# A change to a kernel

A Trainium2 kernel in Tile. Each change is traced through the code before it is run; then its result is given, and at the end why.

## The inputs

From the reference program:

~~~python
kernel_name = 'mk_seq_preln_d1_jaxref_r4_85541d'
_drawn_inputs = setup_inputs
def setup_inputs(seed: int=0):
    np.random.seed(seed)
    _w = jnp.asarray
    def _L0_attn_setup():
        import jax, jax.numpy as jnp
        import numpy as np
        B, T, D, H = (64, 128, 256, 256)
        key = jax.random.key(seed)
        k1, k2, k3 = jax.random.split(key, 3)
        scale = 0.02
        return {'x': jax.random.normal(k1, (B, T, D), dtype=jnp.float32), 'Wi': jax.random.normal(k2, (H, D), dtype=jnp.float32) * scale, 'bi': jnp.zeros((H,), dtype=jnp.float32), 'Wh': jax.random.normal(k3, (H, H), dtype=jnp.float32) * scale, 'bh': jnp.zeros((H,), dtype=jnp.float32)}
    _L0_attn_in = _L0_attn_setup()
    def _L0_ffn_setup():
        import jax, jax.numpy as jnp
        import numpy as np
        B, T, D = (4, 512, 256)
        H, DH, E, SEL = (8, 64, 5, 2)
        def _topk_mask(logits, k):
            _, idx = jax.lax.top_k(logits, k)
            return jnp.sum(jax.nn.one_hot(idx, logits.shape[-1], dtype=logits.dtype), axis=-2)
        key = jax.random.key(seed)
        ks = jax.random.split(key, 7)
        s = 0.02
        x = jax.random.normal(ks[0], (B, T, D), dtype=jnp.float32)
        Wq = jax.random.normal(ks[1], (D, H * DH), dtype=jnp.float32) * s
        Wk = jax.random.normal(ks[2], (D, H * DH), dtype=jnp.float32) * s
        Ws = jax.random.normal(ks[3], (D, H * E), dtype=jnp.float32) * s
        Wd = jax.random.normal(ks[4], (D, H * E), dtype=jnp.float32) * s
        Wv = jax.random.normal(ks[5], (E, D, DH), dtype=jnp.float32) * s
        Wo = jax.random.normal(ks[6], (E, DH, D), dtype=jnp.float32) * s
        return {'x': x, 'Wq': Wq, 'Wk': Wk, 'Ws': Ws, 'Wd': Wd, 'Wv': Wv, 'Wo': Wo}
    _L0_ffn_in = _L0_ffn_setup()
    _d = {'L0_attn_x': _L0_attn_in['x'], 'L0_attn_Wi': _L0_attn_in['Wi'], 'L0_attn_bi': _L0_attn_in['bi'], 'L0_attn_Wh': _L0_attn_in['Wh'], 'L0_attn_bh': _L0_attn_in['bh'], 'L0_ffn_Wq': _L0_ffn_in['Wq'], 'L0_ffn_Wk': _L0_ffn_in['Wk'], 'L0_ffn_Ws': _L0_ffn_in['Ws'], 'L0_ffn_Wd': _L0_ffn_in['Wd'], 'L0_ffn_Wv': _L0_ffn_in['Wv'], 'L0_ffn_Wo': _L0_ffn_in['Wo']}
    _x0 = _d['L0_attn_x']
    _d['L0_attn_x'] = jax.random.normal(jax.random.fold_in(jax.random.key(seed), 1), (2, 2048, 256), dtype=_x0.dtype)
    del _x0
    return _d
def setup_inputs(seed=0):
    import zlib
    import numpy as np
    out = dict(_drawn_inputs(seed))
    spreads = {'L0_attn_bi': (0.0, 0.1), 'L0_attn_bh': (0.0, 0.1)}
    factors = {'L0_ffn_Wq': 8.0,
     'L0_ffn_Wk': 8.0,
     'L0_ffn_Ws': 7.448,
     'L0_ffn_Wd': 5.795,
     'L0_ffn_Wv': 2.752,
     'L0_ffn_Wo': 2.773}
    for name, (base, spread) in spreads.items():
        noise = np.random.default_rng([zlib.crc32(name.encode()), seed]).standard_normal(out[name].shape)
        drawn = base * np.exp(spread * noise) if base else spread * noise
        out[name] = jnp.asarray(drawn.astype(out[name].dtype))
    for name, factor in factors.items():
        out[name] = (out[name] * factor).astype(out[name].dtype)
    return out
~~~

## The kernel

This version passes the check below. Parts that the changes do not touch are left out, as marked.

~~~python
from contextlib import ExitStack
import concourse.bass as bass
import concourse.tile as tile
from concourse import mybir
from concourse.masks import make_identity
from concourse._compat import with_exitstack
F32 = mybir.dt.float32
I32 = mybir.dt.int32
AF = mybir.ActivationFunctionType
ALU = mybir.AluOpType
AX = mybir.AxisListType
P = 128
EPS = 1e-5
PSUM = bass.MemoryType.PSUM
@with_exitstack
def rnn_then_switchhead_kernel(
# ... lines 17 to 28 left out
    Wo: bass.AP,
    out: bass.AP,
):
    nc = tc.nc
    B, T, D = x.shape
    E, _, DH = Wv.shape
    H = Wq.shape[1] // DH
    KC = D // P
    NCH = T // P
    NP = H // 2
    QB = 512
    NQ = T // QB
    QS = QB // P
    ED = E * DH
    HE = H * E
    SCALE = float(DH) ** -0.5
    const = ctx.enter_context(tc.tile_pool(name="const", bufs=1))
    keep = ctx.enter_context(tc.tile_pool(name="keep", bufs=1))
    rw = ctx.enter_context(ExitStack())
    rconst = rw.enter_context(tc.tile_pool(name="rconst", bufs=1))
    xt = []
    for c in range(NCH):
        t = rconst.tile([P, B, D], F32, tag=f"x{c}", name=f"x{c}")
# ... lines 52 to 58 stand in the diff
            out=xt[c], in_=x.rearrange("b (n s) d -> s n b d", s=NCH)[c]
        )
    load_x(0)
    wi = rconst.tile([P, KC, D], F32, name="wi")
    wh = rconst.tile([P, KC, D], F32, name="wh")
    bias = rconst.tile([P, 2, KC], F32, name="bias")
    bsum = rconst.tile([P, KC], F32, name="bsum")
    nc.scalar.dma_start(out=wi, in_=WiT.rearrange("(c p) h -> p c h", p=P))
    nc.scalar.dma_start(out=wh, in_=WhT.rearrange("(c p) h -> p c h", p=P))
    with nc.allow_non_contiguous_dma(reason="two columns of biases"):
        nc.scalar.dma_start(out=bias[:, 0, :], in_=bi.rearrange("(c p) -> p c", p=P))
        nc.scalar.dma_start(out=bias[:, 1, :], in_=bh.rearrange("(c p) -> p c", p=P))
    ident = const.tile([P, P], F32, name="ident")
# ... lines 72 to 94 stand in the diff
    nc.vector.memset(unit, 1.0)
    den_low = const.tile([P, B * H * NQ], F32, name="den_low")
    xT_of = [keep.tile([P, KC, T], F32, name=f"xT{b}") for b in range(B)]
    gates_of = [keep.tile([P, NCH, 2 * HE], F32, name=f"gates{b}") for b in range(B)]
    gl_of = {}
    def new_logits(b, k):
        gl_of[b, k] = keep.tile([P, NCH // 2, 2 * HE], F32, tag=f"gl{k}", name=f"gl{b}_{k}")
    def stats(dst, src):
        nc.vector.bn_stats(dst[0], src)
        nc.vector.bn_aggr(dst[1], dst[0])
    def roots(pool, var, n, nm):
        got = {}
        def begin():
            v = pool.tile([P, n], F32, tag="rt_v", name=f"v{nm}")
            nc.vector.tensor_scalar(v, var, EPS, None, ALU.add)
            half = pool.tile([P, n], I32, tag="rt_i", name=f"i{nm}")
            nc.vector.tensor_scalar(half, v.bitcast(I32), 1, None, ALU.logical_shift_right)
            y = pool.tile([P, n], I32, tag="rt_y", name=f"y{nm}")
            nc.vector.tensor_scalar(y, half, -1.0, float(0x5F3759DF), ALU.mult, ALU.add)
            got["v"], got["y"] = v, y.bitcast(F32)
        def better(k):
            v, y = got["v"], got["y"]
            a = pool.tile([P, n], F32, tag="rt_a", name=f"a{nm}_{k}")
# ... lines 118 to 135 left out
    HN = NCH // 2
# ... lines 137 to 139 left out
    def choose(pool, scratch, b, c0, nm):
        G = 8 * 2 * H
        got = {}
        def pair(d):
            if d == 1:
                got[0] = pool.tile([P, G, E], F32, tag="rank", bufs=1, name=f"rank{nm}")
            rank = got[0]
            if d == 1:
                nc.scalar.copy(rank, base.unsqueeze(1).to_broadcast([P, G, E]))
            g = gl_of[b, c0 // HN].rearrange("p c (g e) -> p (c g) e", e=E)
            w = E - d
            above = scratch([P, G, w], f"ge{nm}_{d}")
            nc.vector.tensor_tensor(above, g[:, :, 0:w], g[:, :, d:], ALU.is_ge)
            nc.vector.tensor_tensor(rank[:, :, d:], rank[:, :, d:], above, ALU.add)
            nc.vector.tensor_tensor(rank[:, :, 0:w], rank[:, :, 0:w], above, ALU.subtract)
        def settle():
            sg = scratch([P, 8, HE], f"sg{nm}")
            nc.scalar.activation(sg, gl_of[b, c0 // HN][:, :, 0:HE], AF.Sigmoid)
            gt = gates_of[b][:, c0 : c0 + 8, :]
            nc.vector.tensor_scalar(
                gt.rearrange("p c (g e) -> p (c g) e", e=E), got[0], 1.5, None, ALU.is_lt
            )
            nc.vector.tensor_tensor(gt[:, :, 0:HE], gt[:, :, 0:HE], sg, ALU.mult)
        return [lambda d=d: pair(d) for d in range(1, E)] + [settle]
    TOL = 4 * 2.0**-23
    S0 = 2
    apart = const.tile([P, 1], F32, name="apart")
    IN = [(0, 2), (2, 2), (4, 4), (8, 4), (12, 4)]
    OUT = [(0, 8), (8, 4), (12, 4)]
    with tc.tile_pool(name="prep", bufs=2) as pp, tc.tile_pool(
        name="lna", bufs=2
    ) as lnp, tc.tile_pool(name="step", bufs=2) as sp, tc.tile_pool(
        name="ps_f", bufs=2, space=PSUM
    ) as ps_f, tc.tile_pool(name="ps_h", bufs=1, space=PSUM) as ps_h, tc.manual_schedule():
# ... lines 174 to 183 left out
                st = lnp.tile([P, 6], F32, tag="st", name=f"sta{c}_{b}")
# ... lines 185 to 191 left out
            nb = lnp.tile([P, n * B], F32, tag="nb", name=f"nba{g}")
# ... lines 193 to 197 left out
            xn = pp.tile([P, B, D], F32, tag="xn", bufs=3, name=f"xn{c}")
# ... lines 199 to 220 left out
            tp = ps_f.tile([P, KC, B, P], F32, tag="tp", name=f"tpa{c}")
# ... lines 222 to 286 left out
        mv2 = lnp.tile([P, NCH, 2], F32, tag="mv2", bufs=1, name="mv2")
        root_of = {}
        def residual(c):
            tp = ps_f.tile([P, B, KC, P], F32, tag="tp", name=f"tpb{c}")
# ... lines 291 to 297 left out
            st = lnp.tile([P, 6], F32, tag="st2", name=f"stb{c}")
            stats((st, mv2[:, c, :]), xt[c][:, 0, :])
            g = group_out[c]
            c0, n = OUT[g]
# ... lines 302 to 307 left out
            nb = lnp.tile([P, n], F32, tag="nb2", name=f"nbb{g}")
            offset(nb, m[:, :, 0], got["y"])
            root_of[g] = (got["y"], nb)
        def norm(c):
            g = group_out[c]
            r, nb = root_of[g]
            k = c - OUT[g][0]
            xn = pp.tile([P, D], F32, tag="xn2", bufs=4, name=f"xn2_{c}")
# ... lines 316 to 324 left out
        def turn(c):
            xn = made.pop(("n", c))
            tp = ps_f.tile([P, KC, P], F32, tag="px", name=f"tpc{c}")
# ... lines 328 to 330 left out
        def logits(c):
            if c % HN == 0:
                new_logits(0, c // HN)
            pg = ps_h.tile([P, 2 * HE], F32, tag="pg", name=f"pg{c}")
# ... lines 335 to 343 left out
        def compare():
# ... lines 345 to 347 left out
            good = sp.tile([P, KC, B, NS], F32, tag="good", bufs=1, name="good")
            nc.vector.tensor_scalar(good, off, TOL, None, ALU.is_le)
            nc.vector.scalar_tensor_tensor(good, off, -TOL, good, ALU.is_ge, ALU.mult)
            count = sp.tile([P, 1], F32, tag="count", bufs=1, name="count")
            nc.vector.tensor_reduce(
                count, good.rearrange("p c b n -> p (c b n)"), AX.X, ALU.add
            )
            nc.vector.tensor_scalar(apart, count, float(N) - 0.5, None, ALU.is_lt)
        jobs = {}
        for c in range(NCH):
            k = 9 + c // 2 if c < 8 else max(OUT[group_out[c]][0] + OUT[group_out[c]][1] + 1, 9 + c // 2)
            k += (c % 2) if c >= 12 else 0
            jobs.setdefault(k, []).append((norm, c))
            jobs.setdefault(k + 1, []).append((turn, c))
            jobs.setdefault(k + 2, []).append((logits, c))
        for k in range(max(jobs) + 1):
            if k < S:
                step_b(k)
            if 1 <= k <= S:
                residual(k - 1)
            for f, c in jobs.get(k, []):
# ... lines 369 to 399 stand in the diff
            for g in range(4):
                o, d0 = g // 2, h * DH + g % 2 * R
                nc.tensor.matmul(
                    pk[g * R : (g + 1) * R],
                    lhsT=wk[:, kc, d0 : d0 + R],
                    rhs=xc[:, kc, c0 // 2 : (c0 + HC) // 2, o, :],
                    start=kc == 0,
                    stop=kc == KC - 1,
                    tile_position=(0, g * R),
                )
# ... lines 410 to 416 stand in the diff
                nc.tensor.matmul(
                    pq[g * R : (g + 1) * R, :],
                    lhsT=wq[:, kc, d0 : d0 + R],
                    rhs=xT_of[b][:, kc, n * QB : (n + 1) * QB],
                    start=kc == 0,
                    stop=kc == KC - 1,
                    tile_position=(0, g * R),
                )
        q = ap.tile([P, QB], F32, tag="q", name=f"q{i}_{part}")
        qs = ap.tile([P, QB], F32, tag="qs", name=f"qs{i}_{part}")
        nc.scalar.mul(q, pq, -SCALE)
        nc.sync.dma_start(out=qs[0:DH, :], in_=q[DH:P, :])
# ... lines 429 to 465 stand in the diff
        pr = xq_of.pop(("p", i, part))
        nc.vector.tensor_reduce(v_of[i][:, 4 * part : 4 * part + 4, :], pr, AX.X, ALU.add)
# ... lines 468 to 474 stand in the diff
                nc.tensor.matmul(
                    ss[g * R : (g + 1) * R, o, :],
                    lhsT=k_of[i][half, c, g * R : (g + 1) * R],
                    rhs=q_of[i, n][o][half, :],
                    start=True,
                    stop=True,
                    tile_position=(o * DH, g * R),
                )
        return ss
    def stage(t, ss):
        u, c = t // HC, t % HC
        if c == 0:
            part_of[u] = ap.tile([P, HC], F32, tag="part", name=f"part{u}")
        p = ap.tile([P, 2, QB], F32, tag="p", bufs=RING, name=f"p{t}")
        nc.vector.tensor_scalar(
            p, ss, 1.0, None, ALU.mult, ALU.min, accum_out=part_of[u][:, c : c + 1]
        )
        ring[t] = p
        if c == HC - 1:
# ... lines 494 to 517 stand in the diff
        if c == 0:
            o_of[u] = ps_o.tile([P, QH], F32, tag="o", name=f"o{u}")
        for o in range(2):
            for g in range(2):
                nc.tensor.matmul(
                    o_of[u][g * DH : (g + 1) * DH, :],
                    lhsT=v_of[i][:, 2 * c + o, :],
                    rhs=ring[t][:, o, g * QH : (g + 1) * QH],
                    start=c == 0 and o == 0,
                    stop=c == HC - 1 and o == 1,
# ... lines 528 to 752 stand in the diff
    with tc.If(flag > 0):
        with tc.tile_pool(name="fr", bufs=1) as fr, tc.tile_pool(
            name="f2", bufs=2
        ) as f2, tc.tile_pool(name="ps_x", bufs=2, space=PSUM) as ps_x:
            def bank(shape, nm):
                return ps_x.tile(shape, F32, tag="x", name=nm)
            wia = fr.tile([P, KC, D], F32, name="wia")
            wha = fr.tile([P, KC, D], F32, name="wha")
            ba = fr.tile([P, 2, KC], F32, name="ba")
# ... lines 762 to 764 left out
            with nc.allow_non_contiguous_dma(reason="two columns of biases"):
                nc.sync.dma_start(out=ba[:, 0, :], in_=bi.rearrange("(c p) -> p c", p=P))
                nc.sync.dma_start(out=ba[:, 1, :], in_=bh.rearrange("(c p) -> p c", p=P))
            nc.vector.tensor_tensor(bs, ba[:, 0, :], ba[:, 1, :], ALU.add)
# ... lines 769 to 772 left out
            def rows_of(c, nm):
                xa = f2.tile([P, B, D], F32, tag="xa", name=f"xa{nm}{c}")
                nc.sync.dma_start(out=xa, in_=x.rearrange("b (n s) d -> s n b d", s=NCH)[c])
                return xa
            def normal(xa, nm):
                mv = f2.tile([P, B, 2], F32, tag="mva", name=f"mv{nm}")
                for b in range(B):
                    st = f2.tile([P, 6], F32, tag="sta", name=f"st{nm}_{b}")
# ... lines 781 to 784 left out
                xn = f2.tile([P, B, D], F32, tag="xna", name=f"xn{nm}")
# ... lines 786 to 795 left out
            for c in range(NCH):
                xn = normal(rows_of(c, "p"), f"fa{c}")
                tp = bank([P, KC, B, P], f"tpf{c}")
# ... lines 799 to 836 left out
            for k in range(2):
                for b in range(B):
                    new_logits(b, k)
                    for c in range(k * HN, (k + 1) * HN):
# ... lines 841 to 844 left out
                        tp = bank([P, KC, P], f"tpg{b}_{c}")
# ... lines 846 to 852 left out
                        st = f2.tile([P, 6], F32, tag="stb", name=f"stg{b}_{c}")
# ... lines 854 to 857 left out
                        xn = f2.tile([P, D], F32, tag="xnb", name=f"xng{b}_{c}")
                        nc.vector.tensor_scalar(
                            xn, xa, mv[:, 0, 0:1], got["y"], ALU.subtract, ALU.mult
                        )
                        tq = bank([P, KC, P], f"tph{b}_{c}")
                        for kc in range(KC):
                            nc.tensor.transpose(
                                tq[:, kc, :], xn[:, kc * P : (kc + 1) * P], ident
                            )
                        nc.vector.tensor_copy(xT_of[b][:, :, c * P : (c + 1) * P], tq)
                        pg = bank([P, 2 * HE], f"pgf{b}_{c}")
                        pv = bank([P, E, DH], f"pvf{b}_{c}")
                        for kc in range(KC):
                            nc.tensor.matmul(
                                pg,
                                lhsT=xT_of[b][:, kc, c * P : (c + 1) * P],
                                rhs=wsd[:, kc, :],
                                start=kc == 0,
                                stop=kc == KC - 1,
                            )
                        for kc in range(KC):
# ... lines 879 to 885 stand in the diff
                        nc.scalar.copy(gl_of[b, k][:, c % HN, :], pg)
                        xe = f2.tile([P, DH, E], F32, tag="xe", name=f"xe{b}_{c}")
                        nc.scalar.copy(xe, pv.rearrange("p e k -> p k e"))
                        nc.sync.dma_start(out=xvd[b, c // 4][:, c % 4], in_=xe)
                    for f in choose(f2, bank, b, k * HN, f"f{b}_{k}"):
                        f()
        with tc.tile_pool(name="rows", bufs=1) as rows, tc.tile_pool(
            name="row2", bufs=2
        ) as row2, tc.tile_pool(name="ps_a", bufs=1, space=PSUM) as ps_a, tc.tile_pool(
            name="ps_b", bufs=2, space=PSUM
        ) as ps_b:
            for b in range(B):
                nc.sync.dma_start(out=gd[:, :, b, :], in_=gates_of[b])
                ya = rows.tile([P, NCH, E, DH], F32, tag="ya", name=f"ya{b}")
                nc.vector.memset(ya, 0.0)
                with tc.For_i(0, H, 1) as h:
                    wqk = rows.tile([P, 2, KC, DH], F32, tag="wqk", name=f"wqk{b}")
                    gv = rows.tile([P, NCH, E], F32, tag="gv", name=f"gv{b}")
                    gm = rows.tile([P, NCH, E], F32, tag="gm", name=f"gm{b}")
                    for j, W in enumerate((Wq, Wk)):
# ... lines 906 to 925 left out
                    for j, f in enumerate((SCALE, 1.0)):
                        for n in range(NQ):
                            pj = ps_b.tile([DH, QB], F32, tag="pj", name=f"pj{b}_{j}_{n}")
# ... lines 929 to 937 left out
                    for c in range(NCH):
# ... lines 939 to 956 left out
                        for j in range(NCH):
                            pt = ps_b.tile([P, P], F32, tag="pj", name=f"pt{b}_{c}_{j}")
                            nc.tensor.transpose(pt, ea[:, j * P : (j + 1) * P], ident)
                            eT = row2.tile([P, P], F32, tag="eT", name=f"eT{b}_{c}_{j}")
                            nc.scalar.copy(eT, pt)
                            nc.tensor.matmul(
# ... lines 963 to 966 left out
                                stop=j == NCH - 1,
                            )
                        ra = row2.tile([P, 1], F32, tag="ra", name=f"ra{b}_{c}")
                        nc.vector.reciprocal(ra, da)
                        mra = row2.tile([P, E], F32, tag="mra", name=f"mra{b}_{c}")
                        nc.vector.tensor_scalar(mra, gm[:, c, :], ra, None, ALU.mult)
                        pra = row2.tile([P, E, DH], F32, tag="pra", name=f"pra{b}_{c}")
                        nc.vector.tensor_tensor(
                            pra,
                            oa.unsqueeze(1).to_broadcast([P, E, DH]),
                            mra.unsqueeze(2).to_broadcast([P, E, DH]),
                            ALU.mult,
# ... lines 979 to 1000 stand in the diff
def kernel(
    L0_attn_x,
    L0_attn_Wi,
    L0_attn_bi,
    L0_attn_Wh,
    L0_attn_bh,
    L0_ffn_Wq,
    L0_ffn_Wk,
# ... lines 1009 to 1012 left out
):
# ... lines 1014 to 1016 left out
    ins = {
        "x": L0_attn_x,
        "WiT": np.asarray(L0_attn_Wi).T,
        "bi": L0_attn_bi,
        "WhT": np.asarray(L0_attn_Wh).T,
# ... lines 1022 to 1042 left out
~~~

## The check

Each version is built for the chip and then run in the instruction-level simulator with its race detector on. The run must end, and the outputs must be finite and agree with the reference within bounds. A version can fail by a data race, a semaphore race, a deadlock, NaN or inf, wrong values, a read of memory that it has not written, or a refusal by the build. The simulator fills memory that was never written with NaN and refuses most reads of bytes that still belong to an earlier tile. Tile gives a tile its slot at its first write; tiles of one tag take their slots in the order in which the code first writes them, while other ready work may be reordered; a deadlock over slots is found when the kernel is built.

## Change 1, to the kernel above

~~~diff
--- before.py
+++ after.py
@@ -52,7 +52,7 @@
         xt.append(t)
     dram = ctx.enter_context(tc.tile_pool(name="dram", bufs=1, space=bass.MemoryType.DRAM))
     x1d = dram.tile([NCH, P, B, D], F32, name="x1d")
-    yd = dram.tile([B, T // 512, P, 4, E, DH], F32, name="yd")
+    yd = dram.tile([B, T // 512, P, 2, E, 2, DH], F32, name="yd")
     xvd = dram.tile([B, NCH // 4, P, 4, DH, E], F32, name="xvd")
     def load_x(c):
         nc.sync.dma_start(
@@ -72,23 +72,22 @@
     make_identity(nc, ident)
     for c in range(1, NCH):
         load_x(c)
-    wsd = const.tile([P, KC, 2 * HE], F32, name="wsd")
+    wvg = const.tile([P, KC, ED + 2 * HE], F32, name="wvg")
+    wsd = wvg[:, :, ED:]
     nc.scalar.dma_start(out=wsd[:, :, 0:HE], in_=Ws.rearrange("(c p) g -> p c g", p=P))
     nc.scalar.dma_start(out=wsd[:, :, HE:], in_=Wd.rearrange("(c p) g -> p c g", p=P))
     wq = const.tile([P, KC, H * DH], F32, name="wq")
     wk = const.tile([P, KC, H * DH], F32, name="wk")
-    wv = const.tile([P, KC, E, DH], F32, name="wv")
-    wo = const.tile([P, (ED + P - 1) // P, D], F32, name="wo")
+    wo = const.tile([P, E, D], F32, name="wo")
     nc.sync.dma_start(out=wq, in_=Wq.rearrange("(c p) h -> p c h", p=P))
     nc.sync.dma_start(out=wk, in_=Wk.rearrange("(c p) h -> p c h", p=P))
     for kc in range(KC):
         nc.sync.dma_start(
-            out=wv[:, kc], in_=Wv[:, kc * P : (kc + 1) * P, :].rearrange("e p k -> p e k")
+            out=wvg[:, kc, 0:ED].rearrange("p (e k) -> p e k", k=DH),
+            in_=Wv[:, kc * P : (kc + 1) * P, :].rearrange("e p k -> p e k"),
         )
-    wo_rows = Wo.rearrange("e k d -> (e k) d")
-    o_chunks = [(i, min(P, ED - i)) for i in range(0, ED, P)]
-    for i, (r0, n) in enumerate(o_chunks):
-        nc.sync.dma_start(out=wo[0:n, i, :], in_=wo_rows[r0 : r0 + n, :])
+    for g in range(2):
+        nc.sync.dma_start(out=wo[g * DH : (g + 1) * DH], in_=Wo.rearrange("e k d -> k e d"))
     ones32 = const.tile([P, 32], F32, name="ones32")
     nc.vector.memset(ones32, 1.0)
     unit = const.tile([P, 1], F32, name="unit")
@@ -369,31 +368,34 @@
                 f(c)
         compare()
     rw.close()
-    U_T = NCH // 4
-    LE = U_T + 1
-    LAG = U_T + 2
-    RING = 2 * (LAG + 1) + 1
+    RUN = 4
+    U_T = NCH // 2 // RUN
+    LAG = U_T
+    RING = RUN * (LAG + 1) + 2
     TINY = 2.0**-60
     att = ctx.enter_context(ExitStack())
     ap = att.enter_context(tc.tile_pool(name="attn", bufs=2))
-    ps_s = att.enter_context(tc.tile_pool(name="ps_s", bufs=2, space=PSUM))
-    ps_o = att.enter_context(tc.tile_pool(name="ps_o", bufs=2, space=PSUM))
-    ps_m = att.enter_context(tc.tile_pool(name="ps_m", bufs=2, space=PSUM))
+    ps_s = att.enter_context(tc.tile_pool(name="ps_s", bufs=3, space=PSUM))
+    ps_o = att.enter_context(tc.tile_pool(name="ps_o", bufs=1, space=PSUM))
+    ps_m = att.enter_context(tc.tile_pool(name="ps_m", bufs=1, space=PSUM))
     def misc(shape, nm):
         return ps_m.tile(shape, F32, tag="m", name=nm)
+    def wide(nm):
+        return ps_s.tile([P, 2, QB], F32, tag="s", name=nm)
     heads = [(b, h) for b in range(B) for h in range(H)]
     units = [(i, n) for i in range(len(heads)) for n in range(NQ)]
-    NT = len(units) * U_T
+    NU = len(units)
+    HC = NCH // 2
+    NT = NU * HC
     k_of, v_of, q_of, xq_of, y_of = {}, {}, {}, {}, {}
-    ring, part_of, low_of, o_of, es_of = {}, {}, {}, {}, {}
-    HC = NCH // 2
+    ring, part_of, low_of, o_of, es_of, pd_of = {}, {}, {}, {}, {}, {}
     R = 32
     QH = QB // 2
     def keys(i, part):
         b, h = heads[i]
         if part == 0:
             k_of[i] = ap.tile([P, HC, P], F32, tag="k", name=f"k{i}")
-        pk = misc([P, HC // 2, P], f"pk{i}_{part}")
+        pk = wide(f"pk{i}_{part}")[:, 0].rearrange("p (c n) -> p c n", n=P)
         c0 = part * HC
         xc = xT_of[b].rearrange("p k (c o n) -> p k c o n", o=2, n=P)
         for kc in range(KC):
@@ -410,7 +412,7 @@
         nc.scalar.copy(k_of[i][:, c0 // 2 : (c0 + HC) // 2, :], pk)
     def queries(i, part):
         b, h = heads[i]
-        pq = misc([P, QB], f"pq{i}_{part}")
+        pq = wide(f"pq{i}_{part}")[:, 0]
         for kc in range(KC):
             for g in range(4):
                 n, d0 = 2 * part + g // 2, h * DH + g % 2 * R
@@ -429,37 +431,56 @@
         nc.sync.dma_start(out=qs[DH:P, :], in_=q[0:DH, :])
         q_of[i, 2 * part] = (q, qs)
         q_of[i, 2 * part + 1] = (qs, q)
-    def experts(b, c):
-        if c % 4 == 0:
-            xq_of["x", b] = ap.tile([P, 4, DH, E], F32, tag="xw", bufs=1, name=f"xw{b}_{c}")
-        pv = misc([P, E, DH], f"pv{b}_{c}")
-        for kc in range(KC):
-            nc.tensor.matmul(
-                pv.rearrange("p e k -> p (e k)"),
-                lhsT=xT_of[b][:, kc, c * P : (c + 1) * P],
-                rhs=wv[:, kc].rearrange("p e k -> p (e k)"),
-                start=kc == 0,
-                stop=kc == KC - 1,
-            )
-        nc.scalar.copy(xq_of["x", b][:, c % 4], pv.rearrange("p e k -> p k e"))
-        if c % 4 == 3:
-            nc.sync.dma_start(out=xvd[b, c // 4], in_=xq_of["x", b])
+    def experts(b, j):
+        if j % 2 == 0:
+            xq_of["x", b] = ap.tile([P, 4, DH, E], F32, tag="xw", name=f"xw{b}_{j}")
+        xw = xq_of["x", b]
+        lo, hi = (0, ED) if b == 0 else (0, ED + 2 * HE)
+        pv = wide(f"pv{b}_{j}")
+        for o in range(2):
+            c = 2 * j + o
+            for kc in range(KC):
+                nc.tensor.matmul(
+                    pv[:, o, lo:hi],
+                    lhsT=xT_of[b][:, kc, c * P : (c + 1) * P],
+                    rhs=wvg[:, kc, lo:hi],
+                    start=kc == 0,
+                    stop=kc == KC - 1,
+                )
+        nc.scalar.copy(
+            xw[:, 2 * (j % 2) : 2 * (j % 2) + 2],
+            pv[:, :, 0:ED].rearrange("p o (e k) -> p o k e", k=DH),
+        )
+        if b > 0:
+            if 2 * j % HN == 0:
+                new_logits(b, 2 * j // HN)
+            c = 2 * j % HN
+            nc.scalar.copy(gl_of[b, 2 * j // HN][:, c : c + 2, :], pv[:, :, ED:hi])
+        if j % 2:
+            nc.sync.dma_start(out=xvd[b, j // 2], in_=xw)
+            if b == 0:
+                xq_of[0, j // 2] = xw
     def fetch(i, part):
         xq = ap.tile([P, 4, DH, E], F32, tag="xq", bufs=1, name=f"xq{i}_{part}")
         nc.sync.dma_start(out=xq, in_=xvd[heads[i][0], part])
         xq_of[i, part] = xq
+    def gate(i, part):
+        b, h = heads[i]
+        pw = misc([P, 4, E], f"pw{i}_{part}")
+        nc.scalar.copy(pw, gates_of[b][:, 4 * part : 4 * part + 4, h * E : (h + 1) * E])
+        xq_of["w", i, part] = pw
     def mix(i, part):
         b, h = heads[i]
         if part == 0:
             v_of[i] = ap.tile([P, NCH, DH], F32, tag="v", name=f"v{i}")
         w = gates_of[b][:, 4 * part : 4 * part + 4, h * E : (h + 1) * E]
-        pr = ap.tile([P, 4, DH, E], F32, tag="pr", bufs=1, name=f"pr{i}_{part}")
+        tag = "xq" if i == 0 and part % 2 else "pr"
+        pr = ap.tile([P, 4, DH, E], F32, tag=tag, bufs=1, name=f"pr{i}_{part}")
         xq = xq_of.pop((i, part))
         if i == 0:
             nc.gpsimd.tensor_tensor(pr, xq, w.unsqueeze(2).to_broadcast([P, 4, DH, E]), ALU.mult)
         else:
-            pw = misc([P, 4, E], f"pw{i}_{part}")
-            nc.scalar.copy(pw, w)
+            pw = xq_of.pop(("w", i, part))
             nc.vector.tensor_tensor(pr, xq, pw.unsqueeze(2).to_broadcast([P, 4, DH, E]), ALU.mult)
         xq_of["p", i, part] = pr
     def mix_sum(i, part):
@@ -468,7 +489,7 @@
     def scores(t):
         i, n = units[t // HC]
         c = t % HC
-        ss = ps_s.tile([P, 2, QB], F32, tag="s", name=f"s{t}")
+        ss = wide(f"s{t}")
         for g in range(4):
             for o in range(2):
                 half = slice(o * DH, (o + 1) * DH)
@@ -494,24 +515,27 @@
             one = ap.tile([P, 1], F32, tag="one", name=f"one{u}")
             nc.vector.tensor_reduce(one, part_of.pop(u), AX.X, ALU.min)
             part_of["one", u] = one
-    def turn_low(u):
+    def find_low(u):
         pl = misc([P, P], f"pl{u}")
         nc.tensor.transpose(pl, part_of.pop(("one", u)).to_broadcast([P, P]), ident)
-        part_of["pl", u] = pl
-    def spread_low(u):
         low_of[u] = ap.tile([P, 1], F32, tag="low", name=f"low{u}")
-        nc.vector.tensor_reduce(low_of[u], part_of.pop(("pl", u)), AX.X, ALU.min)
+        nc.vector.tensor_reduce(low_of[u], pl, AX.X, ALU.min)
     def exponential(t):
         nc.scalar.activation(ring[t], ring[t], AF.Exp, scale=-1.0, bias=low_of[t // HC])
     def add_up(t):
         u, c = t // HC, t % HC
-        if c == 0:
-            return
-        if c == 1:
-            es_of[u] = ap.tile([P, 2, QB], F32, tag="es", name=f"es{u}")
-        nc.gpsimd.tensor_tensor(
-            es_of[u], ring[t], ring[t - 1] if c == 1 else es_of[u], ALU.add
-        )
+        if c in (1, 6):
+            e = ap.tile([P, 2, QB], F32, tag=f"es{c}", bufs=2 if c == 1 else 1, name=f"es{u}_{c}")
+            nc.gpsimd.tensor_tensor(e, ring[t], ring[t - 1], ALU.add)
+            es_of[u, c] = e
+        elif c in (2, 3, 7):
+            e = es_of[u, 6 if c == 7 else 1]
+            nc.gpsimd.tensor_tensor(e, e, ring[t], ALU.add)
+        elif c == 4:
+            nc.gpsimd.dma_start(out=es_of[u, 1], in_=ring[t], accum_op=ALU.add)
+    def join(u):
+        e = es_of[u] = es_of.pop((u, 1))
+        nc.gpsimd.tensor_tensor(e, e, es_of.pop((u, 6)), ALU.add)
     def products(t):
         u, c = t // HC, t % HC
         i, _ = units[u]
@@ -528,225 +552,277 @@
                 )
         ring.pop(t)
     def take(u):
-        os = ap.tile([P, QH], F32, tag="os", bufs=1, name=f"os{u}")
+        os = ap.tile([P, QH], F32, tag="os", name=f"os{u}")
         nc.scalar.copy(os, o_of.pop(u))
         o_of["s", u] = os
-    def close(u):
-        i, n = units[u]
-        b, h = heads[i]
-        os, es = o_of.pop(("s", u)), es_of.pop(u)
-        pc = misc([P, QB], f"pc{u}")
-        po = pc[:, 0 : QS * DH].rearrange("p (s k) -> p s k", k=DH)
-        pd = pc[:, QS * DH : QS * (DH + R)]
-        pt = pc[:, QS * (DH + R) :]
-        pr = pt.rearrange("p (s r) -> p s r", r=R)[:, :, 0]
-        for s in range(QH // P):
-            nc.tensor.transpose(
-                pc[:, s * P : (s + 1) * P], os[:, s * P : (s + 1) * P], ident
-            )
-        eq = es.rearrange("p o (s g r) -> p o g s r", g=4, r=R)
+    def add_den(pd, src, begin, end):
+        eq = src.rearrange("p o (s g r) -> p o g s r", g=4, r=R)
         for o in range(2):
             for g in range(4):
                 nc.tensor.matmul(
                     pd[g * R : (g + 1) * R, :],
                     lhsT=ones32,
                     rhs=eq[:, o, g],
-                    start=o == 0,
-                    stop=o == 1,
+                    start=begin and o == 0,
+                    stop=end and o == 1,
                     tile_position=(0, g * R),
                 )
+    def turn_result(u):
+        os = o_of.pop(("s", u))
+        po = pd_of[u][:, 0]
+        for s in range(QH // P):
+            nc.tensor.transpose(
+                po[:, s * P : (s + 1) * P], os[:, s * P : (s + 1) * P], ident
+            )
+    def den_place(u):
+        if u not in pd_of:
+            pd_of[u] = wide(f"pc{u}")
+        return pd_of[u][:, 1, 0:P]
+    def denominator(u):
+        add_den(den_place(u), es_of.pop(u), True, True)
+        turn_result(u)
+    def weigh(u):
+        i, n = units[u]
+        b, h = heads[i]
+        pd, pt = pd_of[u][:, 1, 0:P], pd_of[u][:, 1, P : 2 * P]
+        pr = pt.rearrange("p (s r) -> p s r", r=R)[:, :, 0]
         nc.vector.transpose(pt, pd)
         nc.vector.tensor_scalar(
             pr, pr, TINY, None, ALU.max, ALU.min, accum_out=den_low[:, u : u + 1]
         )
         nc.vector.reciprocal(pr, pr)
         mask = gates_of[b][:, n * QS : (n + 1) * QS, HE + h * E : HE + (h + 1) * E]
-        mr = ap.tile([P, QS, E], F32, tag="mr", name=f"mr{u}")
+        mr = ap.tile([P, 2, E, 2], F32, tag="mr", name=f"mr{u}")
         nc.vector.tensor_tensor(
-            mr.rearrange("p (s g) e -> p g s e", g=2),
-            mask.rearrange("p (g s) e -> p g s e", g=2),
-            pr.rearrange("p (g s) -> p g s", g=2).unsqueeze(3).to_broadcast([P, 2, QS // 2, E]),
+            mr,
+            mask.rearrange("p (g s) e -> p s e g", g=2),
+            pr.rearrange("p (g s) -> p s g", g=2).unsqueeze(2).to_broadcast([P, 2, E, 2]),
             ALU.mult,
         )
-        my = ap.tile([P, QS, E, DH], F32, tag="pro", name=f"pro{u}")
+        o_of["m", u] = mr
+    def masked(u, s0, s1):
+        w = s1 - s0
+        po = pd_of[u][:, 0].rearrange("p (s g k) -> p s g k", g=2, k=DH)
+        if s0 == 0:
+            o_of["p", u] = ap.tile([P, 2, E, 2, DH], F32, tag="pro", name=f"pro{u}")
         nc.vector.tensor_tensor(
-            my,
-            po.unsqueeze(2).to_broadcast([P, QS, E, DH]),
-            mr.unsqueeze(3).to_broadcast([P, QS, E, DH]),
+            o_of["p", u][:, s0:s1],
+            po[:, s0:s1].unsqueeze(2).to_broadcast([P, w, E, 2, DH]),
+            o_of["m", u][:, s0:s1].unsqueeze(4).to_broadcast([P, w, E, 2, DH]),
             ALU.mult,
         )
-        o_of["p", u] = my
-    def recall(u):
-        b, n = heads[units[u][0]][0], units[u][1]
-        y_of[b, n] = ap.tile([P, QS, E, DH], F32, tag="y", name=f"y{b}_{n}")
-        nc.sync.dma_start(out=y_of[b, n], in_=yd[b, n])
+        if s1 == 2:
+            pd_of.pop(u)
     def gather(u):
         i, n = units[u]
         b, h = heads[i]
         my = o_of.pop(("p", u))
-        if h == H - 1:
-            nc.vector.tensor_tensor(y_of[b, n], y_of[b, n], my, ALU.add)
-        elif h == 0:
+        if h == 0:
             nc.sync.dma_start(out=yd[b, n], in_=my)
         else:
             nc.gpsimd.dma_start(out=yd[b, n], in_=my, accum_op=ALU.add)
+    def recall(u):
+        b, n = heads[units[u][0]][0], units[u][1]
+        y_of[b, n] = ap.tile([P, 2, E, 2, DH], F32, tag="xw", name=f"y{b}_{n}")
+        nc.sync.dma_start(out=y_of[b, n], in_=yd[b, n])
+    def join_last(u, s0, s1):
+        b, n = heads[units[u][0]][0], units[u][1]
+        y = y_of[b, n][:, s0:s1]
+        nc.vector.tensor_tensor(y, y, o_of["p", u][:, s0:s1], ALU.add)
     mv2 = ap.tile([P, NCH, 2], F32, tag="mv2", bufs=1, name="mv2b")
     later_of = {}
-    def x_fetch(c, nm):
-        xs = ap.tile([P, D], F32, tag="xs", name=f"xs{nm}{c}")
-        nc.sync.dma_start(out=xs, in_=x1d[c, :, 1, :])
-        later_of[nm, c] = xs
-    def x_stats(c):
-        st = ap.tile([P, 6], F32, tag="st2", name=f"st2_{c}")
-        stats((st, mv2[:, c, :]), later_of.pop(("m", c)))
+    def x_fetch(j, nm):
+        xs = ap.tile([P, 2, D], F32, tag="xs", name=f"xs{nm}{j}")
+        nc.sync.dma_start(
+            out=xs, in_=x1d[2 * j : 2 * j + 2, :, 1, :].rearrange("c p d -> p c d")
+        )
+        later_of[nm, j] = xs
+    def x_stats(j):
+        xs = later_of.pop(("m", j))
+        for o in range(2):
+            st = ap.tile([P, 6], F32, tag="st2", name=f"st2_{j}_{o}")
+            stats((st, mv2[:, 2 * j + o, :]), xs[:, o, :])
     root_got, root_ops = roots(ap, mv2[:, :, 1], NCH, "c")
     def x_offset():
         nb = ap.tile([P, NCH], F32, tag="nb2", bufs=1, name="nb2b")
         offset(nb, mv2[:, :, 0], root_got["y"])
         root_got["nb"] = nb
-    def x_norm(c):
-        xs = later_of.pop(("n", c))
-        xn = ap.tile([P, D], F32, tag="xn2", name=f"xn2b_{c}")
-        nc.scalar.activation(
-            xn,
-            xs,
-            AF.Identity,
-            scale=root_got["y"][:, c : c + 1],
-            bias=root_got["nb"][:, c : c + 1],
+    def x_norm(j):
+        xs = later_of.pop(("n", j))
+        xn = ap.tile([P, 2, D], F32, tag="xn2", bufs=1, name=f"xn2b_{j}")
+        for o in range(2):
+            c = 2 * j + o
+            nc.scalar.activation(
+                xn[:, o, :],
+                xs[:, o, :],
+                AF.Identity,
+                scale=root_got["y"][:, c : c + 1],
+                bias=root_got["nb"][:, c : c + 1],
+            )
+        later_of["x", j] = xn
+    def x_turn(j):
+        xn = later_of.pop(("x", j))
+        tp = wide(f"tpd{j}")[:, :, 0 : KC * P].rearrange("p o (k n) -> p o k n", n=P)
+        for o in range(2):
+            for kc in range(KC):
+                nc.tensor.transpose(tp[:, o, kc, :], xn[:, o, kc * P : (kc + 1) * P], ident)
+        nc.scalar.copy(
+            xT_of[1][:, :, 2 * j * P : (2 * j + 2) * P].rearrange("p k (o n) -> p o k n", n=P), tp
         )
-        later_of["x", c] = xn
-    def x_turn(c):
-        xn = later_of.pop(("x", c))
-        tp = misc([P, KC, P], f"tpd{c}")
-        for kc in range(KC):
-            nc.tensor.transpose(tp[:, kc, :], xn[:, kc * P : (kc + 1) * P], ident)
-        nc.scalar.copy(xT_of[1][:, :, c * P : (c + 1) * P], tp)
-    def x_logits(c):
-        if c % HN == 0:
-            new_logits(1, c // HN)
-        pg = misc([P, 2 * HE], f"pgb{c}")
-        for kc in range(KC):
-            nc.tensor.matmul(
-                pg,
-                lhsT=xT_of[1][:, kc, c * P : (c + 1) * P],
-                rhs=wsd[:, kc, :],
-                start=kc == 0,
-                stop=kc == KC - 1,
-            )
-        nc.scalar.copy(gl_of[1, c // HN][:, c % HN, :], pg)
-    yT_of = {}
-    def turn_out(b, c):
-        place = c % 2 * 2 + c % QS // 2
-        yf = y_of[b, c // QS][:, place].rearrange("p e k -> p (e k)")
-        py = misc([P, len(o_chunks), P], f"py{b}_{c}")
-        for k, (r0, m) in enumerate(o_chunks):
-            nc.tensor.transpose(py[0:m, k, :], yf[:, r0 : r0 + m], ident)
-        yT = ap.tile([P, len(o_chunks), P], F32, tag="yT", bufs=1, name=f"yT{b}_{c}")
-        full = sum(m == P for _, m in o_chunks)
-        nc.scalar.copy(yT[:, 0:full, :], py[:, 0:full, :])
-        for k, (r0, m) in enumerate(o_chunks):
-            if m < P:
-                nc.scalar.copy(yT[0:m, k, :], py[0:m, k, :])
-        z = ap.tile([P, D], F32, tag="z", name=f"z{b}_{c}")
-        nc.sync.dma_start(out=z, in_=x1d[c, :, b, :])
-        yT_of[b, c] = (yT, z)
-    def project_out(b, c):
-        yT, z = yT_of.pop((b, c))
-        pz = misc([P, D], f"pz{b}_{c}")
-        for k, (r0, m) in enumerate(o_chunks):
-            nc.tensor.matmul(
-                pz,
-                lhsT=yT[0:m, k, :],
-                rhs=wo[0:m, k, :],
-                start=k == 0,
-                stop=k == len(o_chunks) - 1,
-            )
-        nc.vector.tensor_tensor(z, pz, z, ALU.add)
-        nc.sync.dma_start(out=out[b].rearrange("(n s) d -> s n d", s=NCH)[c], in_=z)
-    first, before, behind = {}, {}, {}
-    def at(table, T, f, *a):
-        table.setdefault(T, []).append(lambda: f(*a))
-    H_T = NQ * U_T
+    z_of, yT_of = {}, {}
+    def rows_out(x, b, n, j):
+        c0 = n * QS + j
+        return x[c0 : c0 + QS // 2 + 1 : QS // 2].rearrange("c p d -> p c d")
+    def turn_out(b, n, j):
+        y = y_of[b, n]
+        py = wide(f"py{b}_{n}_{j}").rearrange("p o (a n) -> p (o a) n", n=P)
+        for e in range(E):
+            nc.tensor.transpose(py[:, e, :], y[:, j, e].rearrange("p g k -> p (g k)"), ident)
+        yT = ap.tile([P, E, P], F32, tag="yT", name=f"yT{b}_{n}_{j}")
+        nc.scalar.copy(yT, py[:, 0:E, :])
+        yT_of[b, n, j] = yT
+    def fetch_out(b, n, j):
+        z = ap.tile([P, 2, D], F32, tag="z", name=f"z{b}_{n}_{j}")
+        nc.sync.dma_start(out=z, in_=rows_out(x1d[:, :, b, :], b, n, j))
+        z_of[b, n, j] = z
+    def project_out(b, n, j):
+        yT, z = yT_of.pop((b, n, j)), z_of.pop((b, n, j))
+        pz = wide(f"pz{b}_{n}_{j}")
+        for e in range(E):
+            for g in range(2):
+                half = slice(g * DH, (g + 1) * DH)
+                nc.tensor.matmul(
+                    pz[:, g, 0:D],
+                    lhsT=yT[half, e, :],
+                    rhs=wo[half, e, :],
+                    start=e == 0,
+                    stop=e == E - 1,
+                    tile_position=(g * DH, 0),
+                )
+        nc.vector.tensor_tensor(z, pz[:, :, 0:D], z, ALU.add)
+        nc.sync.dma_start(
+            out=rows_out(out[b].rearrange("(n s) d -> s n d", s=NCH), b, n, j), in_=z
+        )
+    head, one, two, vec = {}, {}, {}, {}
+    def at(table, W, f, *a):
+        table.setdefault(W, []).append(lambda: f(*a))
+    H_W = NQ * U_T
+    for j, f in enumerate(choose(ap, misc, 0, 0, "a0") + choose(ap, misc, 0, HN, "a1")):
+        at(vec, j // 5, f)
+        if j % 5 == 4:
+            for part in (j // 5 * 2, j // 5 * 2 + 1):
+                at(vec, j // 5, mix, 0, part)
+                at(one, j // 5 + 1, mix_sum, 0, part)
     for i, (b, h) in enumerate(heads):
-        T0 = i * H_T
+        W0 = i * H_W
         if i > 0:
-            at(before, T0 - 2 * U_T + 1, keys, i, 0)
-            at(before, T0 - 2 * U_T + 3, queries, i, 0)
-            at(before, T0 - U_T + 1, keys, i, 1)
-        at(before, T0 + 1, queries, i, 1)
-        if i == 0:
-            for c in range(NCH):
-                at(behind, c // 4, experts, 0, c)
-            for j, f in enumerate(choose(ap, misc, 0, 0, "a0") + choose(ap, misc, 0, HN, "a1")):
-                at(behind, j // 3, f)
+            at(one, W0 - 6, keys, i, 0)
+            at(one, W0 - 4, keys, i, 1)
+            at(one, W0 - 2, queries, i, 0)
+        at(one, W0, queries, i, 1)
         for part in range(4):
-            T = T0 + U_T * (part - 3) if i > 0 else T0 + part
-            D1 = i > 0
-            if i == 1:
-                T = (8, 10, 12, 16)[part]
-            at(behind, T - 1 if D1 else T + 2, fetch, i, part)
-            at(behind, T + 1 if D1 else T + 3, mix, i, part)
-            at(behind, T + 2 if D1 else T + 4, mix_sum, i, part)
-        if h == H - 3 and b + 1 < B:
-            for c in range(NCH):
-                at(behind, T0 + c, experts, b + 1, c)
-    for c in range(NCH):
-        at(behind, 8 + c, x_fetch, c, "m")
-        at(behind, 10 + c, x_stats, c)
-        at(behind, 30 + 2 * c, x_fetch, c, "n")
-        at(before, 32 + 2 * c, x_norm, c)
-        at(behind, 33 + 2 * c, x_turn, c)
-        at(behind, 34 + 2 * c, x_logits, c)
+            if i > 0:
+                W = max(3, W0 - 6 + 2 * part)
+                at(one if W == 3 else head, W - 1, fetch, i, part)
+                at(one, W, gate, i, part)
+                at(vec, W, mix, i, part)
+                at(vec, W, mix_sum, i, part)
+            else:
+                at(two, part // 2, experts, 0, 2 * part)
+                at(two, part // 2, experts, 0, 2 * part + 1)
+    for j in range(NCH // 2):
+        at(head, 4 + j, x_fetch, j, "m")
+        at(vec, 6 + j, x_stats, j)
+        at(head, 17 + 2 * j, x_fetch, j, "n")
+        at(one, 19 + 2 * j, x_norm, j)
+        at(two, 20 + 2 * j, x_turn, j)
+        at(two, 21 + 2 * j, experts, 1, j)
     for j, f in enumerate(root_ops + [x_offset]):
-        at(behind, 27 + j // 2, f)
+        at(vec, 15 + j // 2, f)
     for k in range(2):
         for j, f in enumerate(choose(ap, misc, 1, k * HN, f"b{k}")):
-            at(behind, 51 + 16 * k + j, f)
+            at(vec, 29 + 8 * k + j, f)
     for u, (i, n) in enumerate(units):
         b, h = heads[i]
-        T1 = (u + 1) * U_T
-        at(first, T1, turn_low, u)
-        at(before, T1, spread_low, u)
-        at(before, T1 + LAG, take, u)
-        at(before, T1 + LAG + 1, close, u)
-        at(behind, T1 + LAG + 2, gather, u)
-        if h == H - 1:
-            at(behind, T1 + LAG - 2, recall, u)
-            for s in range(QS):
-                at(behind, T1 + LAG + 3 + s, turn_out, b, n * QS + s)
-                at(before, T1 + LAG + 4 + s, project_out, b, n * QS + s)
+        W = U_T * u + LAG
+        if u == NU - 1:
+            continue
+        at(head, W, find_low, u)
+        at(head, W + 2, join, u)
+        at(one, W + 3, denominator, u)
+        at(vec, W + 3, weigh, u)
+        at(vec, W + 3, masked, u, 0, 2)
+        if h < H - 1:
+            at(one, W + 4, gather, u)
+        else:
+            at(head, W + 2, recall, u)
+            at(vec, W + 4, join_last, u, 0, 2)
+            for j in range(2):
+                at(head, W + 5 + j, fetch_out, b, n, j)
+                at(two, W + 5 + j, turn_out, b, n, j)
+                at(two, W + 6 + j, project_out, b, n, j)
+    def check():
+        worst = ap.tile([P, 1], F32, tag="one", name="worst")
+        nc.vector.tensor_reduce(worst, den_low, AX.X, ALU.min)
+        low = ap.tile([P, 1], F32, tag="low", name="low_den")
+        nc.vector.tensor_scalar(low, worst, TINY, None, ALU.is_le)
+        nc.vector.tensor_tensor(low, low, apart, ALU.add)
+        pf = ps_m.tile([1, 1], F32, tag="m", name="pf")
+        nc.tensor.matmul(pf, lhsT=low, rhs=unit, start=True, stop=True)
+        redo = ap.tile([1, 1], I32, tag="redo", name="redo")
+        nc.vector.tensor_scalar(redo, pf, 0.5, None, ALU.is_gt)
+        return redo
     with tc.manual_schedule():
         keys(0, 0)
         queries(0, 0)
         keys(0, 1)
-        for T in range(NT + LAG + U_T + 5):
-            new = [t for t in (2 * T, 2 * T + 1) if T < NT]
-            exp = [t for t in (2 * (T - LE), 2 * (T - LE) + 1) if 0 <= t < 2 * NT]
-            old = [t for t in (2 * (T - LAG), 2 * (T - LAG) + 1) if 0 <= t < 2 * NT]
-            for t in exp:
+        last = NU - 1
+        b, n = heads[units[last][0]][0], units[last][1]
+        NW = NT // RUN
+        for W in range(NW + LAG):
+            new = [t for t in range(RUN * W, RUN * (W + 1)) if t < NT]
+            old = [t for t in range(RUN * (W - LAG), RUN * (W - LAG + 1)) if t >= 0]
+            for f in head.pop(W, []):
+                f()
+            if W == NW:
+                recall(last)
+                find_low(last)
+            for t in old:
                 exponential(t)
-                add_up(t)
+                if t // HC < last:
+                    add_up(t)
             for t in new:
-                ss = scores(t)
-                stage(t, ss)
+                stage(t, scores(t))
+            for f in one.pop(W, []):
+                f()
             for t in old:
+                if t // HC == last:
+                    c = t % HC
+                    add_den(den_place(last), ring[t], c == 0, c == HC - 1)
                 products(t)
-            for f in first.pop(T, []):
+            if old and W % U_T:
+                take(old[0] // HC)
+            for f in two.pop(W, []):
                 f()
-            for f in before.pop(T, []):
+            for f in vec.pop(W, []):
                 f()
-            for f in behind.pop(T, []):
-                f()
-        assert not first and not before and not behind
-    worst = ap.tile([P, 1], F32, tag="one", name="worst")
-    nc.vector.tensor_reduce(worst, den_low, AX.X, ALU.min)
-    low = ap.tile([P, 1], F32, tag="low", name="low_den")
-    nc.vector.tensor_scalar(low, worst, TINY, None, ALU.is_le)
-    nc.vector.tensor_tensor(low, low, apart, ALU.add)
-    pf = ps_m.tile([1, 1], F32, tag="m", name="pf")
-    nc.tensor.matmul(pf, lhsT=low, rhs=unit, start=True, stop=True)
-    redo = ap.tile([1, 1], I32, tag="one", name="redo")
-    nc.vector.tensor_scalar(redo, pf, 0.5, None, ALU.is_gt)
+        weigh(last)
+        turn_result(last)
+        for j in range(2):
+            fetch_out(b, n, j)
+            masked(last, j, j + 1)
+            join_last(last, j, j + 1)
+        redo = check()
+        W = NW + LAG
+        while head or one or two or vec:
+            for table in (head, one, two, vec):
+                for f in table.pop(W, []):
+                    f()
+            W += 1
+        for j in range(2):
+            turn_out(b, n, j)
+        for j in range(2):
+            project_out(b, n, j)
     flag = nc.values_load(redo[0:1, 0:1], min_val=0, max_val=1)
     att.close()
     gd = dram.tile([P, NCH, B, 2 * HE], F32, name="gd")
@@ -879,7 +955,7 @@
                             nc.tensor.matmul(
                                 pv.rearrange("p e k -> p (e k)"),
                                 lhsT=xT_of[b][:, kc, c * P : (c + 1) * P],
-                                rhs=wv[:, kc].rearrange("p e k -> p (e k)"),
+                                rhs=wvg[:, kc, 0:ED],
                                 start=kc == 0,
                                 stop=kc == KC - 1,
                             )
@@ -979,22 +1055,21 @@
                         )
                         nc.vector.tensor_tensor(ya[:, c], ya[:, c], pra, ALU.add)
                 for c in range(NCH):
-                    yf = ya[:, c].rearrange("p e k -> p (e k)")
-                    pya = ps_b.tile([P, len(o_chunks), P], F32, tag="pj", name=f"pya{b}_{c}")
-                    yTa = row2.tile([P, len(o_chunks), P], F32, tag="yTa", name=f"yTa{b}_{c}")
+                    yTa = row2.tile([DH, E, P], F32, tag="yTa", name=f"yTa{b}_{c}")
                     za = row2.tile([P, D], F32, tag="za", name=f"za{b}_{c}")
                     nc.sync.dma_start(out=za, in_=x1d[c, :, b, :])
-                    for k, (r0, m) in enumerate(o_chunks):
-                        nc.tensor.transpose(pya[0:m, k, :], yf[:, r0 : r0 + m], ident)
-                        nc.scalar.copy(yTa[0:m, k, :], pya[0:m, k, :])
+                    for e in range(E):
+                        pya = ps_b.tile([DH, P], F32, tag="pj", name=f"pya{b}_{c}_{e}")
+                        nc.tensor.transpose(pya, ya[:, c, e, :], ident)
+                        nc.scalar.copy(yTa[:, e, :], pya)
                     pza = ps_a.tile([P, D], F32, tag="oa", name=f"pza{b}_{c}")
-                    for k, (r0, m) in enumerate(o_chunks):
+                    for e in range(E):
                         nc.tensor.matmul(
                             pza,
-                            lhsT=yTa[0:m, k, :],
-                            rhs=wo[0:m, k, :],
-                            start=k == 0,
-                            stop=k == len(o_chunks) - 1,
+                            lhsT=yTa[:, e, :],
+                            rhs=wo[0:DH, e, :],
+                            start=e == 0,
+                            stop=e == E - 1,
                         )
                     nc.vector.tensor_tensor(za, pza, za, ALU.add)
                     nc.sync.dma_start(out=out[b].rearrange("(n s) d -> s n d", s=NCH)[c], in_=za)
~~~

### Trace

**Step 1. The diff in order.**
- `yd` becomes `[B, 4, P, 2, E, 2, DH]`, the same element count in another order.
- `wsd` and `wv` merge into `wvg [P, 2, 400]`. `wo` becomes `[P, E, D]`, with both partition halves loaded.
- Constants: RUN=4, U_T=16//2//4=2, LAG=2, RING=14, NU=64, HC=8, NT=512, NW=128.
- PSUM pools: ps_s 3 slots of 2 banks, ps_o 1 bank, ps_m 1 bank.
- `keys`, `queries`, `experts`, `x_turn`, `turn_out` and `project_out` now use `wide` (tag "s"). `gate` is new on tag "m". `mix` for i=0 alternates tags "pr" and "xq".
- `find_low` merges two steps. `add_up` uses tags "es1" and "es6" plus an accumulating DMA, and `join` is new.
- `close` splits into `denominator`, `turn_result`, `weigh` and `masked`. `recall` takes tag "xw". `join_last` and `fetch_out` (tag "z") are new.
- The schedule tables become head/one/two/vec over windows W, and the last unit gets its own tail.
- The fallback uses `wvg` and transposes each expert separately.

**Step 2. PSUM.** ps_s takes 3×2 banks, and ps_o and ps_m one each: 8 in all. `choose` scratch at d=1 is 128×4 fp32, exactly one bank. In `experts`, each `o` writes at most 400 columns of its own bank. In `turn_out`, five 128-column transposes fill bank 0 and a quarter of bank 1, and none crosses a bank.

**Step 3. SBUF sum in bytes per partition.**
- attn: p 57344; xw 10240; xq 5120; pr 5120; pro 10240; q and qs 8192; k 8192; v 8192; es1 8192; es6 4096; os 2048; z 4096; xs 4096; xn2 2048; yT 5120; rank 2560. These sum to 144896, plus about 1600 of small tiles.
- keep: 32768+10240+5120 = 48128. const: about 17504.
- The total is about 212128 against about 212,800 (about 208 KiB). It fits on the printed tiles, with roughly 0.7 KB spare. Left-out lines could move this slightly.

**Step 4. Ring.** Window W first runs exponentials on 4(W−2).., then stages 4W..4W+3. Live tiles number 12, below 14. At W=2 these are t=0..11; at W=127, t=500..511. `products` pops four each window. No shortage arises here.

**Step 5. Does the denominator cover all eight tiles?** c=1 adds ring[0] and ring[1]. c=2,3 add in place. c=4 goes by DMA accumulate into es1. c=6 adds ring[5] and ring[6], and c=7 adds ring[7]. Every tile counts once. `join(u)` at head 2u+4 touches the DMA's destination, so Tile puts the completion wait there. es6 is freed by that join before c=6 of u+1 at W=2u+5.

**Step 6. Lows and output accumulators.** `one` of u is made at W=2u+1, `find_low(u)` is head 2u+2, and `exponential` of unit u starts in window 2u+2 after the head. `take` runs at odd W=2u+3, before the first product of u+1 at 2u+4, so the single ps_o slot serves.

**Step 7. Tag "m".** `gate` holds the bank from `one` to `mix` in `vec`. At W=30, `vec` lists the mix of i=4 before `choose` b0, because the heads loop is appended first. `find_low` is in `head`, ahead of `gate`. No second tile is needed while `pw` lives.

**Step 8. Tag "s" with pc held.** pc(u) lives from `one` 2u+5 to `masked` in the same window. At W=129, pc63 (from W=128), pc62 and one py or pz make three, which equals the slots.

**Step 9. Tag "xq", one slot.** `fetch(1,1)` is head 3, while `mix(1,0)`, the reader of the previous xq, is vec 3. Does this close a cycle? The sync queue waits for DVE. `mix(1,0)` needs the fetch issued at one 2 and an ACT copy, nothing later on sync. So it is a wait, not a cycle.

**Step 10. Layout of the result.** po holds (s, g, k). `masked` writes (s, E, g, k), with `mr` built as s, e, g from gate index (g s). `turn_out` takes y[:, j, e] as (g k), and `rows_out` picks chunks n·4+j and n·4+j+2. `wo` halves match g. The values are consistent.

**Step 11. Tag "xw" at the end.** `recall` writes y with `tag="xw"`, two slots. For h=7, b=1 the units are 60..63, with W=2u+2. Recalls are at head 124 (u=60), 126 (61) and 128 (62). `if W == NW: recall(last)` puts u=63 in window 128 too. The last reader of y is `turn_out` j=1 at two 2u+8: u=60 at 128, u=61 at 130.
- y62 waits for `turn_out` of 60, j=1, in two[128]. That is reachable: PE work ahead of it needs nothing later on sync.
- y63 then needs y61's slot, freed by `turn_out` of 61, j=1, in two[130]. The loop is `range(NW + LAG)`, that is 0..129. Window 130 runs only in `while head or one or two or vec`.

**Step 12. Does anything before window 130 need y63?** Yes. After the loop, `join_last(last, j, j + 1)` reads y63 on DVE. `check()` then issues DVE reductions and the PE instruction `nc.tensor.matmul(pf, lhsT=low, ...)`, which waits for them. Only after that matmul does PE order contain `turn_out` of 61, j=1. The chain is y63's DMA → that transpose on PE → the pf matmul ahead of it → DVE `low` → `join_last(last)` ahead of it → y63's DMA. It closes if manual scheduling keeps each engine's code order.

**Step 13. Tag "z", two slots, checked apart.** z(61,0) is fetched at head 129 and used in two[130]. The tail calls `fetch_out` for the last unit with j=0 and j=1, then head[130] asks for z(61,1). Both z(last) tiles are read only by the final `project_out` loop. z(last,1) needs the slot of z(61,0), whose final reader is the output DMA in two[130], on the same sync queue behind the waiting fetch. That is a second cycle. Five first writes (last0, last1, 61_1, 62_0, 62_1) meet two slots whose holders finish last.

**Step 14. Fallback.** `wvg[:, kc, 0:ED]` and `wo[0:DH, e, :]` are both loaded in the preamble. yTa and wo have 64 partitions from 0. Nothing wrong shows here.

**Step 15. Weighing.** Arithmetic, banks and main-loop lifetimes hold up. The tail asks two tags for more live tiles than slots, and the releases lie behind the waiting work in code order. The remaining doubt is whether `manual_schedule` allows enough reordering to escape. The forecast is a slot deadlock found at build, over "xw" first and "z" next.

Verdict before the run: it deadlocks (chance of passing: 14 in 100).

### Result

The version deadlocked.

~~~text
DeadlockException: Deadlock detected!
Tile y1_3_14025 (needed by I-14026, InstDMACopy from kernel.py::627) is waiting for a slot of tag 'xw' of pool 'attn' (bufs=2); all of that tag's slots are held by y1_1_13843, y1_2_14023.
If the tiles on a line above must be live at the same time, raise bufs= for their tag or give some of them another tag.
  line 1114, in kernel: with tile.TileContext(nc) as tc:
~~~

## Trying a fix

Steps 11 and 12 found it: y1_3 is y63, and the two 'xw' slots (bufs=2) are held by y1_1 and y1_2, units 61 and 62. The repair must place `recall(last)` after `two[130]`, and the tail's `fetch_out` likewise, for step 13's 'z' cycle.

~~~diff
--- before.py
+++ after.py
@@ -786,5 +786,4 @@
                 f()
             if W == NW:
-                recall(last)
                 find_low(last)
             for t in old:
@@ -810,7 +809,5 @@
         turn_result(last)
         for j in range(2):
-            fetch_out(b, n, j)
             masked(last, j, j + 1)
-            join_last(last, j, j + 1)
         redo = check()
         W = NW + LAG
@@ -820,4 +817,8 @@
                     f()
             W += 1
+        recall(last)
+        for j in range(2):
+            fetch_out(b, n, j)
+            join_last(last, j, j + 1)
         for j in range(2):
             turn_out(b, n, j)
~~~

`check()` needs `weigh(last)` but not y63, so it stays ahead of the drain. The drain now ends all uses of y61, z(61) and z(62) before y63 and the last z tiles ask for slots. The early `masked` calls free pc63, and pro62 and pro63 fill the two "pro" slots. No tile is added. The remaining risk is a fault in the fallback or a value error that the deadlock hid. Chance of passing: 84 in 100.

The patched version passed the check.

The run confirms that the patched order builds and passes, though it was not run on a chip. The patch cures the fault and gives up the early load of y63, plus the tail's `fetch_out` and `join_last` ahead of the drain. The wording before the patch, "must place `recall(last)` after `two[130]`", is too strong: `y_of[b, n]` could take an idle tag. No run tested the 'z' move alone.

## Why change 1 failed

The deciding rule is the one given under "The check": a tile gets its slot at its first write, so that write waits until a holder is released. The deadlock, and the pass of a patch that only moves calls, bear out that the code order under `tc.manual_schedule()` decides here. Before the change one loop ran every window, and the `recall` of unit u+2 stood in the same `behind` list after the last `turn_out` of unit u, so each release was emitted ahead of the request.

On a chip. The build stops while the instructions are being ordered, so no program exists and nothing reaches a chip.

The trace in hindsight. Steps 11 and 12 hold and decide the case: they give the slots, their holders and the cycle through the pf matmul. The result settles the doubt in step 15: no reordering escaped the cycle on "xw". Step 13's second cycle, over "z", is not shown by the message; the patched version lacks it, because `fetch_out` for the last unit now follows the leftover windows. Step 3 rested partly on left-out lines, and step 12 on an assumed code order under manual scheduling.

To carry over. When a software-pipelined tail is pulled ahead of leftover scheduled windows, list for each tag the window of every first write and of the last reader of each holder, and check, wherever all of the tag's slots are held at a first write, that at least one holder's last reader does not have to wait, through the order of its engine or a chain of waits, for work that needs the new tile.
